# A change to a kernel

A Trainium2 kernel in Tile for eight cores. Each change is traced through the code before it is run; then its result is given, and at the end why.

## The inputs

From the reference program:

~~~python
kernel_name = 'mk_seq_preln_d2_jaxref_r8_9adbea'
~~~

The reference program's inputs, by name, type and shape, before any split over the cores:

~~~text
L0_attn_x: bfloat16 [8, 256, 128]
L0_attn_w_qkv: bfloat16 [384, 128]
L0_attn_w_out: bfloat16 [128, 128]
L0_ffn_w_gate_w: bfloat16 [128, 8]
L0_ffn_w_gate_b: bfloat16 [8]
L0_ffn_W1: bfloat16 [8, 128, 32]
L0_ffn_b1: bfloat16 [8, 32]
L0_ffn_W2: bfloat16 [8, 32, 128]
L0_ffn_b2: bfloat16 [8, 128]
L1_attn_w_kv_down: bfloat16 [128, 128]
L1_attn_w_kv_up: bfloat16 [128, 2048]
L1_attn_w_q: bfloat16 [128, 1024]
L1_attn_w_out: bfloat16 [1024, 128]
L1_ffn_w_in: bfloat16 [512, 128]
L1_ffn_w_out: bfloat16 [128, 256]
L1_ffn_w1: bfloat16 [512, 128]
L1_ffn_w2: bfloat16 [8, 128, 256]
L1_ffn_wg: bfloat16 [2, 128]
L1_ffn_we: bfloat16 [8, 128]
L1_ffn_gb: bfloat16 [2]
L1_ffn_eb: bfloat16 [8]
~~~

## The kernel

This version passes the check below.

~~~python
import ml_dtypes
import numpy as np
import concourse.bass as bass
import concourse.tile as tile
from concourse import bass_isa, mybir
F32 = mybir.dt.float32
BF16 = mybir.dt.bfloat16
I32 = mybir.dt.int32
ALU = mybir.AluOpType
ACT = mybir.ActivationFunctionType
AX = mybir.AxisListType
GROUPS = [list(range(8))]
NEG = -30000.0
def input_shard_spec():
    return {"L0_attn_x": (("core_a", "core_b", "hbm"), None, None)}
def _consts():
    p = np.arange(128)
    ident = np.eye(128)
    keep = (p[:, None] <= p[None, :]).astype(np.float64)
    neg = np.where(p[:, None] <= p[None, :], 0.0, -1e30)
    s = np.arange(256)
    w = np.where(s[:, None] > s[None, :], 1.0, 0.0) + np.where(s[:, None] == s[None, :], -512.0, 0.0)
    w0, w1 = w[0::2], w[1::2]
    bd = np.zeros((128, 16, 9))
    for h in range(16):
        bd[h * 8 : h * 8 + 8, h, :] = 1.0
    jm = np.zeros((128, 4))
    jm[p, (p // 8) % 4] = 1.0
    sel = np.zeros((128, 16))
    sel[p[:48], p[:48] % 16] = 1.0
    negkq = np.where(p[:, None] <= p[None, :], 0.0, NEG)
    parts = [ident, np.eye(128) - 1.0 / 128, jm, bd.reshape(128, 144), keep, neg, w0, w1, negkq, sel]
    names = ["ident", "cen", "jm", "bd", "keep", "neg", "w0", "w1", "negkq", "sel"]
    offs, o = {}, 0
    for n, a in zip(names, parts):
        offs[n] = (o, a.shape[1])
        o += a.shape[1]
    return np.concatenate(parts, 1).astype(ml_dtypes.bfloat16), offs
def bc(ap, axis, n):
    a = ap.unsqueeze(axis)
    shape = list(a.shape)
    shape[axis] = n
    return a.broadcast_to(shape)
def kernel(tc: tile.TileContext, ins: dict, outs: list) -> None:
    nc = tc.nc
    out = outs[0]
    cdata, offs = _consts()
    V, S, P, T = nc.vector, nc.scalar, nc.gpsimd, nc.tensor
    with (
        tc.sbuf_pool(name="cst", bufs=1) as cst,
        tc.sbuf_pool(name="act", bufs=1) as sb,
        tc.sbuf_pool(name="work", bufs=2) as wk,
        tc.psum_pool(name="ps", bufs=5) as psp,
        tc.psum_pool(name="px", bufs=1) as pxp,
        tc.psum_pool(name="pt", bufs=2) as ptp,
    ):
        def ps(shape, name, dtype=F32):
            return psp.tile(shape, dtype, name=name, tag="ps")
        def psx(shape, name, dtype=F32):
            return pxp.tile(shape, dtype, name=name, tag="px")
        def pst(shape, name, dtype=F32):
            return ptp.tile(shape, dtype, name=name, tag="pt")
        def mm(o, l, r, start=True, stop=True):
            return T.matmul(o, l, r, start=start, stop=stop, skip_group_check=True)
        def load(eng, name, shape, src):
            t = cst.tile(shape, BF16, name=name)
            eng.dma_start(out=t[:], in_=src)
            return t
        wz = cst.tile([128, 256], BF16, name="wz")
        V.memset(wz[:], 1.0)
        wps = []
        def warm(n):
            for _ in range(n):
                mm(wps[-1][:], wz[:, 0:128], wz[:])
        blk = lambda a: a.rearrange("(i p) d -> p i d", p=128)
        xb = load(nc.sync, "xb", [128, 2, 128], ins["L0_attn_x"][0, :, :].rearrange("(p i) d -> p i d", i=2))
        cc_dram = nc.inline_tensor(cdata, name="kconsts")
        cb = cst.tile([128, cdata.shape[1]], BF16, name="cb")
        c1 = offs["keep"][0]
        nc.scalar.dma_start(out=cb[:, 0:c1], in_=cc_dram[:, 0:c1])
        wqkv = load(nc.sync, "wqkv", [128, 3, 128], blk(ins["L0_attn_w_qkv"][:, :]))
        nc.scalar.dma_start(out=cb[:, c1:], in_=cc_dram[:, c1:])
        wo0 = load(nc.sync, "wo0", [128, 128], ins["L0_attn_w_out"][:, :])
        wdn = load(nc.sync, "wdn", [128, 128], ins["L1_attn_w_kv_down"][:, :])
        wq = load(nc.sync, "wq", [128, 1024], ins["L1_attn_w_q"][:, :])
        wup = load(nc.sync, "wup", [128, 2048], ins["L1_attn_w_kv_up"][:, :])
        wg0 = load(nc.gpsimd, "wg0", [128, 8], ins["L0_ffn_w_gate_w"][:, :])
        gb0 = load(nc.gpsimd, "gb0", [128, 8], ins["L0_ffn_w_gate_b"][:].unsqueeze(0).broadcast_to([128, 8]))
        w1e = load(nc.gpsimd, "w1e", [128, 8, 32], ins["L0_ffn_W1"][:, :, :].rearrange("e d h -> d e h"))
        w2e = load(nc.gpsimd, "w2e", [128, 2, 128], blk(ins["L0_ffn_W2"][:, :, :].flatten_outer_dims()))
        b1b = load(nc.gpsimd, "b1b", [128, 2], ins["L0_ffn_b1"][:, :].flatten().rearrange("(j p) -> p j", p=128))
        b2e = load(nc.gpsimd, "b2e", [8, 128], ins["L0_ffn_b2"][:, :])
        wo1 = load(nc.sync, "wo1", [128, 8, 128], blk(ins["L1_attn_w_out"][:, :]))
        win = cst.tile([128, 8, 128], BF16, name="win")
        nc.sync.dma_start(out=win[:, 0:4], in_=blk(ins["L1_ffn_w_in"][:, :]))
        nc.sync.dma_start(out=win[:, 4:8], in_=blk(ins["L1_ffn_w1"][:, :]))
        wof = load(nc.sync, "wof", [128, 256], ins["L1_ffn_w_out"][:, :])
        w2f = load(nc.sync, "w2f", [128, 8, 256], ins["L1_ffn_w2"][:, :, :].rearrange("e d h -> d e h"))
        wge = cst.tile([10, 128], BF16, name="wge")
        nc.gpsimd.dma_start(out=wge[0:2], in_=ins["L1_ffn_wg"][:, :])
        nc.gpsimd.dma_start(out=wge[2:10], in_=ins["L1_ffn_we"][:, :])
        b10 = cst.tile([128, 10], BF16, name="b10")
        nc.gpsimd.dma_start(out=b10[:, 0:2], in_=ins["L1_ffn_gb"][:].unsqueeze(0).broadcast_to([128, 2]))
        nc.gpsimd.dma_start(out=b10[:, 2:10], in_=ins["L1_ffn_eb"][:].unsqueeze(0).broadcast_to([128, 8]))
        def c(name):
            o, n = offs[name]
            return cb[:, o : o + n]
        ident = c("ident")
        RSQRT, EXP = "abs_reciprocal_sqrt_and_small", "exp_and_others"
        S.preload_act_table_set(RSQRT)
        eps = cst.tile([128, 1], F32, name="eps")
        V.memset(eps[:], 1e-5)
        ENG = {mybir.EngineType.PE, mybir.EngineType.DVE, mybir.EngineType.Activation, mybir.EngineType.Pool}
        ones = cst.tile([128, 1], BF16, name="ones")
        V.memset(ones[:], 1.0)
        ones32 = cst.tile([128, 1], F32, name="ones32")
        V.memset(ones32[:], 1.0)
        ident32 = cst.tile([128, 128], F32, name="ident32")
        jm = cst.tile([128, 4], F32, name="jm")
        def transposes(dst, srcs, eng, nrow=128):
            n = len(srcs)
            pt = pst([128, 8, 128], "ptr", BF16)
            for i, s_ in enumerate(srcs):
                T.transpose(pt[:, i, 0:nrow], s_, ident[0:nrow, 0:nrow])
            if eng is S:
                S.copy(dst, pt[:, 0:n, 0:nrow])
            else:
                eng.tensor_copy(dst, pt[:, 0:n, 0:nrow])
        def ln_tiles(nm):
            return [sb.tile([128, 2, k], F32, name=n + nm) for n, k in (("st", 6), ("mv", 2), ("rs", 1))]
        def ln_stats(xf, tiles):
            st, mv, rs = tiles
            for i in (0, 1):
                V.bn_stats(st[:, i, :], xf[i])
            for i in range(2):
                V.bn_aggr(mv[:, i, :], st[:, i, :])
            S.activation(rs[:], mv[:, :, 1:2], ACT.Abs_reciprocal_sqrt, bias=eps[:])
        def residual(x, xp, tiles):
            st, mv, rs = tiles
            for i in range(2):
                V.bn_stats(st[:, i, :], xp[i][:])
                S.copy(x[:, 1 - i, :], xp[1 - i][:])
            for i in range(2):
                V.bn_aggr(mv[:, i, :], st[:, i, :])
            S.activation(rs[:], mv[:, :, 1:2], ACT.Abs_reciprocal_sqrt, bias=eps[:])
        def ln_xn(xf, tiles):
            st, mv, rs = tiles
            xn = wk.tile([128, 2, 128], BF16, name="xn")
            for i in range(2):
                V.tensor_scalar(xn[:, i, :], xf[:, i, :], mv[:, i, 0:1], rs[:, i], ALU.subtract, ALU.mult)
            return xn
        def ln_T(xn, nm, split=True):
            xnT = sb.tile([128, 256], BF16, name="xnT_" + nm)
            xnTv = xnT[:].rearrange("d (p i) -> d i p", i=2)
            pts = [ps([128, 128], "ptx", BF16) for i in range(2)]
            for i in range(2):
                T.transpose(pts[i][:], xn[:, i, :], ident)
            for i in range(2):
                if i == 1 and split:
                    S.copy(xnTv[:, i, :], pts[i][:])
                else:
                    V.tensor_copy(xnTv[:, i, :], pts[i][:])
            return xnT
        def raw_logits(xf, x32, lp, w32, W):
            xp = ps([128, 2, 128], "xTp")
            for i in range(2):
                T.transpose(xp[:, i, :], xf[:, i, :], ident32[:])
            S.copy(x32[:], xp[:])
            warm(W)
            for i in range(2):
                mm(lp[:, i, :], x32[:, i, :], w32, i == 0)
        P.tensor_copy(ident32[:], ident)
        b1f = cst.tile([128, 2], F32, name="b1f")
        va = sb.tile([128, 2, 16, 65], BF16, name="va")
        P.memset(va[:, :, :, 64:65], 1.0)
        v1 = sb.tile([128, 2, 16, 9], BF16, name="v1")
        P.memset(v1[:, :, :, 8:9], 1.0)
        wqkvT = cst.tile([128, 3, 128], BF16, name="wqkvT")
        wdo = cst.tile([128, 2, 128], BF16, name="wdo")
        wdT, wo0T = wdo[:, 0], wdo[:, 1]
        wqT = cst.tile([128, 8, 128], BF16, name="wqT")
        wdkT = cst.tile([128, 8, 128], BF16, name="wdkT")
        am = cst.tile([128, 8, 2, 128], BF16, name="am")
        winT = cst.tile([128, 8, 128], BF16, name="winT")
        wofT = cst.tile([128, 2, 128], BF16, name="wofT")
        w2T = cst.tile([128, 2, 8, 128], BF16, name="w2T")
        wgeT = cst.tile([128, 10], BF16, name="wgeT")
        wgec = cst.tile([128, 10], F32, name="wgec")
        wp_w2 = []
        x2h = sb.tile([128, 2, 2, 128], BF16, name="x2h")
        def split_hi_lo(h, x):
            P.tensor_copy(h[:, 0], x[:])
            P.tensor_tensor(h[:, 1], x[:], h[:, 0], ALU.subtract)
        wdv = cst.tile([128, 2, 512], BF16, name="wdv")
        wgc = cst.tile([128, 8], F32, name="wgc")
        with tc.manual_schedule(engines=ENG):
            V.tensor_copy(jm[:], c("jm"))
            wps.append(psx([128, 256], "warm"))
            warm(13)
            wq_pt = pst([128, 3, 128], "ptr3", BF16)
            for i in range(3):
                T.transpose(wq_pt[:, i, :], wqkv[:, i, :], ident)
            warm(3)
            lna = ln_tiles("a0")
            ln_stats([xb[:, 0, :], xb[:, 1, :]], lna)
            S.preload_act_table_set(EXP)
            V.tensor_copy(wqkvT[:], wq_pt[:, 0:3, :])
            xn = ln_xn(xb, lna)
            xnT = ln_T(xn, "a0")
            warm(3)
            qk_ps = ps([128, 2, 256], "qkps")
            for j in (1, 0):
                mm(qk_ps[:, j, :], wqkvT[:, j, :], xnT[:])
            kv_ps = ps([128, 2, 2, 128], "kvps")
            for i in range(2):
                mm(kv_ps[:, i], xnT[:, i * 128 : i * 128 + 128], wqkvT[:, 1:3, :])
            phiT = sb.tile([128, 2, 256], BF16, name="phiT")
            qx = sb.tile([128, 4, 256], BF16, name="qx")
            eqk = sb.tile([128, 2, 256], BF16, name="eqk")
            rq = sb.tile([128, 256], F32, name="rq")
            phik = sb.tile([128, 128], BF16, name="phik")
            ekk = sb.tile([128, 128], BF16, name="ekk")
            S.activation(eqk[:, 1, :], qk_ps[:, 1, :], ACT.Exp)
            S.activation(rq[:], qk_ps[:, 0, :], ACT.Relu, scale=-1.0)
            S.activation(eqk[:, 0, :], rq[:], ACT.Exp, scale=-1.0)
            S.activation(rq[:, 0:128], kv_ps[:, 0, 0, :], ACT.Relu, scale=-1.0)
            S.activation(ekk[:], rq[:, 0:128], ACT.Exp, scale=-1.0)
            S.preload_act_table_set(RSQRT)
            V.tensor_scalar(eqk[:, 1, :], eqk[:, 1, :], 1.0, None, ALU.min)
            for j in (1, 0):
                V.scalar_tensor_tensor(phiT[:, j, :], qk_ps[:, j, :], 0.0, eqk[:, j, :], ALU.max, ALU.add)
            pt_wd = pst([128, 2, 128], "ptw", BF16)
            T.transpose(pt_wd[:, 0, :], wdn[:], ident)
            T.transpose(pt_wd[:, 1, :], wo0[:], ident)
            pt_wq = pst([128, 8, 128], "ptq", BF16)
            for j in range(8):
                T.transpose(pt_wq[:, j, :], wq[:, 128 * j : 128 * j + 128], ident)
            for j in range(4):
                if j == 3:
                    S.activation(qx[:, j, :], phiT[:, 0, :], ACT.Copy, scale=jm[:, j : j + 1])
                else:
                    V.tensor_scalar(qx[:, j, :], phiT[:, 0, :], jm[:, j : j + 1], None, ALU.mult)
            S.copy(v1[:, :, :, 0:8], kv_ps[:, :, 1, :].rearrange("p i (h e) -> p i h e", e=8))
            S.copy(wdo[:], pt_wd[:])
            V.scalar_tensor_tensor(phik[:], kv_ps[:, 0, 0, :], 0.0, ekk[:], ALU.max, ALU.add)
            at0 = sb.tile([128, 2, 16, 128], BF16, name="at0")
            keep = c("keep")
            def wdk(j):
                wp = pst([128, 4, 128], "wdkps")
                for u in range(4):
                    mm(wp[:, u, :], wup[:, 128 * (4 * j + u) : 128 * (4 * j + u) + 128], wdT)
                return wp
            def score(i, g):
                sp = ps([128, 4, 128], "scps")
                r = slice(32 * g, 32 * g + 32)
                mm(sp[:], phiT[r, 1, i * 128 : i * 128 + 128], qx[r, :, i * 128 : i * 128 + 128])
                return sp
            def masked(i, g, sp, how):
                dst = at0[:, i, 4 * g : 4 * g + 4, :]
                if how == "V":
                    V.tensor_tensor(dst, sp[:], bc(keep, 1, 4), ALU.mult)
                elif how == "M":
                    mm(sp[:], ident, bc(c("neg"), 1, 4), False, True)
                    S.activation(dst, sp[:], ACT.Relu)
                else:
                    S.copy(dst, sp[:])
                    P.affine_select(dst, dst, pattern=[[0, 4], [1, 128]], compare_op=ALU.is_ge, fill=0.0, base=0, channel_multiplier=-1)
            warm(5)
            u0 = [score(0, g) for g in range(4)]
            u11, u13 = score(1, 1), score(1, 3)
            masked(0, 0, u0[0], "V")
            masked(0, 1, u0[1], "P")
            masked(0, 2, u0[2], "V")
            masked(0, 3, u0[3], "P")
            V.tensor_copy(wqT[:], pt_wq[:])
            wpk = [wdk(0)]
            u10, u12 = score(1, 0), score(1, 2)
            masked(1, 1, u11, "P")
            masked(1, 3, u13, "P")
            masked(1, 0, u10, "V")
            masked(1, 2, u12, "V")
            P.tensor_copy(b1f[:], b1b[:])
            wpk.append(wdk(1))
            for j in range(2):
                S.copy(wdkT[:, 4 * j : 4 * j + 4, :], wpk[j][:])
            warm(4)
            s_ps = ps([128, 144], "sps")
            mm(s_ps[:], phik[:], v1[:, 0].rearrange("p h e -> p (h e)"))
            sbd = sb.tile([128, 144], BF16, name="sbd")
            V.tensor_tensor(sbd[:], s_ps[:], c("bd"), ALU.mult)
            oT = sb.tile([128, 256], BF16, name="oT")
            den = sb.tile([128, 2, 16], F32, name="den")
            o0 = sb.tile([128, 2, 16, 8], BF16, name="o0")
            def numer(i):
                nps = ps([128, 16, 9], "nps")
                for k, g in enumerate((0, 1, 2, 3) if i == 0 else (1, 3, 0, 2)):
                    for h in range(4 * g, 4 * g + 4):
                        mm(nps[:, h, :], at0[:, i, h, :], v1[:, i, h, :], k == 0 and h == 4 * g, i == 0)
                if i == 1:
                    mm(nps[:].rearrange("p h e -> p (h e)"), phiT[:, 0, 128:256], sbd[:], False, True)
                return nps
            def norm(i, nps):
                V.tensor_scalar(den[:, i], nps[:, :, 8], 1e-6, None, ALU.max)
                V.reciprocal(den[:, i], den[:, i])
                V.tensor_tensor(o0[:, i], nps[:, :, 0:8], bc(den[:, i], 2, 8), ALU.mult)
                pt = ps([128, 128], "pto", BF16)
                T.transpose(pt[:], o0[:, i].rearrange("p h e -> p (h e)"), ident)
                return pt
            def amul(par, j, eng):
                wp = pst([128, 4, 128], "amps")
                b = 64 * par
                for u in range(4):
                    mm(wp[:, u, :], wqT[b : b + 64, 4 * j + u, :], wdkT[b : b + 64, 4 * j + u, :])
                dst = am[:, 4 * j : 4 * j + 4, par, :]
                if eng is S:
                    S.activation(dst, wp[:], ACT.Copy, scale=0.125)
                else:
                    V.tensor_scalar(dst, wp[:], 0.125, None, ALU.mult)
            def dvmul(j, eng):
                wp = pst([128, 512], "wdvps")
                mm(wp[:], wdT, wup[:, 1024 + 512 * j : 1536 + 512 * j])
                if eng is S:
                    S.copy(wdv[:, j, :], wp[:])
                else:
                    V.tensor_copy(wdv[:, j, :], wp[:])
            n0 = numer(0)
            amul(0, 0, S)
            amul(1, 0, S)
            n1 = numer(1)
            gp = ps([128, 8], "gp")
            mm(gp[:], c("cen"), wg0[:])
            S.copy(wgc[:], gp[:])
            warm(3)
            pt0 = norm(0, n0)
            amul(0, 1, S)
            amul(1, 1, S)
            warm(3)
            pt1 = norm(1, n1)
            V.tensor_copy(oT[:, 0:128], pt0[:])
            V.tensor_copy(oT[:, 128:256], pt1[:])
            x1p = [ps([128, 128], "op0") for i in range(2)]
            for i in range(2):
                mm(x1p[i][:], ident, xb[:, i, :], True, False)
            warm(3)
            for i in range(2):
                mm(x1p[i][:], oT[:, i::2], wo0T, False, True)
            wp_win = pst([128, 8, 128], "ptwin", BF16)
            for j in range(8):
                T.transpose(wp_win[:, j, :], win[:, j, :], ident)
            x1 = sb.tile([128, 2, 128], F32, name="x1")
            lnb = ln_tiles("f0")
            residual(x1, x1p, lnb)
            S.preload_act_table_set("gelu_and_others")
            x32 = sb.tile([128, 2, 128], F32, name="x32_f0")
            lp = ps([128, 2, 8], "lgp")
            warm(2)
            xTp = ps([128, 2, 128], "xTp")
            for i in range(2):
                T.transpose(xTp[:, i, :], x1[:, i, :], ident32[:])
            S.copy(x32[:], xTp[:])
            x2p = [ps([128, 128], "f0ps") for i in range(2)]
            for i in range(2):
                mm(x2p[i][:], ident32[:], x1[:, i, :], True, False)
            V.tensor_copy(winT[:], wp_win[:])
            xn = ln_xn(x1, lnb)
            for i in range(2):
                mm(lp[:, i, :], x32[:, i, :], wgc[:], i == 0)
            rs = lnb[2]
            lg = sb.tile([128, 2, 8], F32, name="lg")
            top = sb.tile([128, 2, 8], F32, name="top")
            un = sb.tile([128, 2, 8], BF16, name="un")
            for i in range(2):
                V.scalar_tensor_tensor(lg[:, i, :], lp[:, i, :], rs[:, i], gb0[:], ALU.mult, ALU.add)
            lga = sb.tile([128, 9, 16], F32, name="lga")
            with tc.collective(replica_groups=GROUPS, shared_outs=[lga[:, 0:8, :]], sems=1) as cc:
                (recv,) = cc.sems
                inc = cc.remote_dma_broadcast_einops(lga[:, 0:8, :], lg[:].rearrange("p a b -> p (a b)"), remote_sem=recv, repeat="R p f -> S p R f")
                cc.wait_inc(recv, inc, acquire=[lga[:, 0:8, :]])
            xnT = ln_T(xn, "f0", False)
            for i in range(2):
                V.max(top[:, i, :], lg[:, i, :])
                V.tensor_scalar(un[:, i, :], lg[:, i, :], top[:, i, 1:2], None, ALU.is_lt)
            warm(2)
            h_ps = ps([128, 2, 256], "hps")
            hg = sb.tile([128, 2, 256], BF16, name="hg")
            for j in range(2):
                mm(h_ps[:, j, :], w1e[:, 4 * j : 4 * j + 4, :].rearrange("p e h -> p (e h)"), xnT[:])
            unx = sb.tile([128, 2, 8, 32], BF16, name="unx")
            hm = sb.tile([128, 2, 256], BF16, name="hm")
            sel8 = sb.tile([8, 256], BF16, name="sel8")
            flag = sb.tile([1, 1], F32, name="flag")
            few = sb.tile([1, 8], F32, name="few")
            x2 = sb.tile([128, 2, 128], F32, name="x2")
            lnc = ln_tiles("a1")
            vv = ps([128, 2, 256], "vv")
            v8 = ps([8, 256], "v8")
            def selection():
                for i in range(2):
                    for j in range(2):
                        mm(vv[:, j, :], unx[:, i, 4 * j : 4 * j + 4, :].rearrange("p e h -> p (e h)"), c("w%d" % i), j == 0 and i == 0, i == 1)
                for i in range(2):
                    mm(v8[:], un[:, i, :], c("w%d" % i), i == 0, i == 1)
            S.copy(unx[:, 0], bc(un[:, 0], 2, 32))
            for j in range(2):
                S.activation(hg[:, j, :], h_ps[:, j, :], ACT.Gelu, bias=b1f[:, j : j + 1])
            cnt_ps = pst([1, 8], "cntps")
            for i in range(2):
                mm(cnt_ps[:], ones[:], un[:, i, :], i == 0, i == 1)
            V.tensor_copy(unx[:, 1], bc(un[:, 1], 2, 32))
            V.tensor_scalar(few[:], cnt_ps[:], 128.0, None, ALU.is_lt, ALU.add, accum_out=flag[:])
            selection()
            rv = nc.values_load(flag[0:1, 0:1].bitcast(I32), min_val=0, max_val=2**30)
            with tc.If(rv > 0):
                S.preload_act_table_set(EXP)
                V.tensor_copy(lga[:, 8, :], lg[:].rearrange("p i e -> p (i e)"))
                la = lga[:].rearrange("p r (i e) -> p (r i) e", e=8)
                tpa = sb.tile([128, 18, 8], F32, name="tpa")
                gz = sb.tile([128, 18, 8], F32, name="gz")
                gs = sb.tile([128, 18], F32, name="gs")
                gm = sb.tile([128, 18, 8], F32, name="gm")
                for k in range(18):
                    V.max(tpa[:, k, :], la[:, k, :])
                V.tensor_tensor(gz[:], la, tpa[:, :, 0:1].broadcast_to([128, 18, 8]), ALU.subtract)
                S.activation(gz[:], gz[:], ACT.Exp)
                V.tensor_tensor(gm[:], la, tpa[:, :, 1:2].broadcast_to([128, 18, 8]), ALU.is_ge)
                V.tensor_reduce(gs[:], gz[:], AX.X, ALU.add)
                V.reciprocal(gs[:], gs[:])
                V.tensor_tensor(gm[:], gm[:], gz[:], ALU.mult)
                V.tensor_tensor(gm[:], gm[:], bc(gs[:], 2, 8), ALU.mult)
                dsum = sb.tile([128, 16], F32, name="dsum")
                V.tensor_reduce(dsum[:], gm[:, 0:16, :].rearrange("p (r i) e -> p (i e) r", i=2), AX.X, ALU.add)
                V.tensor_scalar(dsum[:], dsum[:], 1e-6, None, ALU.add)
                V.reciprocal(dsum[:], dsum[:])
                route = sb.tile([128, 16], F32, name="route")
                V.scalar_tensor_tensor(route[:], gm[:, 16:18, :].rearrange("p i e -> p (i e)"), 8.0, dsum[:], ALU.mult, ALU.mult)
                parts = sb.tile([128, 3, 16], BF16, name="parts")
                rest = sb.tile([128, 2, 16], F32, name="rest")
                V.tensor_copy(parts[:, 0, :], route[:])
                V.tensor_tensor(rest[:, 0, :], route[:], parts[:, 0, :], ALU.subtract)
                V.tensor_copy(parts[:, 1, :], rest[:, 0, :])
                V.tensor_tensor(rest[:, 1, :], rest[:, 0, :], parts[:, 1, :], ALU.subtract)
                V.tensor_copy(parts[:, 2, :], rest[:, 1, :])
                rt_ps = pst([48, 128], "rtps", BF16)
                T.transpose(rt_ps[:], parts[:].rearrange("p k c -> p (k c)"), ident)
                rT = sb.tile([48, 128], BF16, name="rT")
                V.tensor_copy(rT[:], rt_ps[:])
                junk = [sb.tile([128, 256], BF16, name="junk%d" % k) for k in range(2)]
                rank = [sb.tile([128, 2, 4], F32, name="rank%d" % k) for k in range(2)]
                for k in range(4):
                    rb = pst([128, 2, 256], "rb")
                    es_ = (2 * (k // 2) + 4 * (k % 2), 2 * (k // 2) + 4 * (k % 2) + 1)
                    for q, e_ in enumerate(es_):
                        for i in range(2):
                            hot = c("sel")[0:48, 8 * i + e_ : 8 * i + e_ + 1].broadcast_to([48, 128])
                            mm(rb[:, q, 128 * i : 128 * i + 128], hot, rT[:], q == 0 and i == 0, True)
                    for q, e_ in enumerate(es_):
                        for i in range(2):
                            r1 = route[:, 8 * i + e_ : 8 * i + e_ + 1]
                            acc = rank[k % 2][:, i, e_ % 4 : e_ % 4 + 1]
                            if k % 2 == 0:
                                V.tensor_scalar(junk[0][:], rb[:, q, :], r1, None, ALU.is_gt, ALU.add, accum_out=acc)
                            else:
                                S.activation(junk[1][:], rb[:, q, :], ACT.Sign, bias=r1, scale=-1.0, accum_out=acc)
                V.scalar_tensor_tensor(un[:, :, 0:4], rank[0][:], 127.5, un[:, :, 0:4], ALU.is_gt, ALU.max)
                V.scalar_tensor_tensor(un[:, :, 4:8], rank[1][:], -0.5, un[:, :, 4:8], ALU.is_lt, ALU.max)
                V.tensor_copy(unx[:], bc(un[:], 3, 32))
                selection()
            S.preload_act_table_set(RSQRT)
            for j in range(2):
                V.scalar_tensor_tensor(hm[:, j, :], vv[:, j, :], -384.0, hg[:, j, :], ALU.is_ge, ALU.mult)
            V.tensor_scalar(sel8[:], v8[:], -384.0, None, ALU.is_ge)
            warm(3)
            for j in range(2):
                for i in range(2):
                    mm(x2p[i][:], hm[:, j, i::2], w2e[:, j, :], False, False)
            for i in range(2):
                mm(x2p[i][:], sel8[:, i::2], b2e[:], False, True)
            wp_w2.append(pst([128, 8, 128], "ptw2", BF16))
            for e_ in range(8):
                T.transpose(wp_w2[0][:, e_, :], w2f[:, e_, 0:128], ident)
            residual(x2, x2p, lnc)
            dvmul(0, S)
            warm(4)
            xn = ln_xn(x2, lnc)
            xnT = ln_T(xn, "a1")
            V.tensor_copy(w2T[:, 0], wp_w2[0][:])
            S.preload_act_table_set(EXP)
            dvmul(1, S)
            split_hi_lo(x2h, x2)
        def ffn_weights(k):
            if k == 0:
                transposes(wgeT[:].unsqueeze(1), [wge[:]], V, nrow=10)
                gp = pst([128, 10], "gp1")
                mm(gp[:], c("cen"), wgeT[:])
                V.tensor_copy(wgec[:], gp[:])
            elif k == 1:
                transposes(w2T[:, 1], [w2f[:, e_, 128:256] for e_ in range(8)], V)
            elif k == 2:
                transposes(wofT[:], [wof[:, 128 * j : 128 * j + 128] for j in range(2)], V)
        gT = sb.tile([128, 16, 256], BF16, name="gT")
        e0 = sb.tile([128, 16, 256], BF16, name="e0")
        e1 = sb.tile([128, 16, 128], BF16, name="e1")
        gmm = []
        def gproj(h2, eng):
            gp_ = ps([128, 2, 256], "gps")
            for u in range(2):
                last = mm(gp_[:, u, :], am[:, h2, u, :], xnT[:])
            gmm.append(last.ins)
            if eng is S:
                S.copy(gT[:, 2 * h2 : 2 * h2 + 2, :], gp_[:])
            else:
                V.tensor_copy(gT[:, 2 * h2 : 2 * h2 + 2, :], gp_[:])
        def causal(a):
            P.affine_select(a, a, pattern=[[0, a.shape[1]], [1, 128]], compare_op=ALU.is_ge, fill=0.0, base=0, channel_multiplier=-1)
        def sc0(h2):
            p0 = ps([128, 2, 256], "t0")
            mm(p0[:], xnT[:, 0:128], gT[:, 2 * h2 : 2 * h2 + 2, :])
            S.activation(e0[:, 2 * h2 : 2 * h2 + 2, :], p0[:], ACT.Exp)
            causal(e0[:, 2 * h2 : 2 * h2 + 2, 0:128])
        def sc1(h4):
            p1 = psx([128, 4, 128], "t1")
            mm(p1[:], xnT[:, 128:256], gT[:, 4 * h4 : 4 * h4 + 4, 128:256])
            S.activation(e1[:, 4 * h4 : 4 * h4 + 4, :], p1[:], ACT.Exp)
            causal(e1[:, 4 * h4 : 4 * h4 + 4, :])
        def vproj(i, u):
            pv = ps([128, 8, 64], "pv")
            mm(pv[:].rearrange("p h d -> p (h d)"), xnT[:, 128 * i : 128 * i + 128], wdv[:, u, :])
            S.copy(va[:, i, 8 * u : 8 * u + 8, 0:64], pv[:])
        yb = sb.tile([128, 2, 16, 64], BF16, name="yb")
        yT = sb.tile([128, 8, 256], BF16, name="yT")
        rden = sb.tile([128, 2, 16], F32, name="rden")
        def pv_(i, h4, alloc=ps):
            yp = alloc([128, 4, 65], "yp")
            for u in range(4):
                h = 4 * h4 + u
                mm(yp[:, u, :], e0[:, h, 128 * i : 128 * i + 128], va[:, 0, h, :], u == 0, i == 0)
                if i == 1:
                    mm(yp[:, u, :], e1[:, h, :], va[:, 1, h, :], False, True)
            V.reciprocal(rden[:, i, 4 * h4 : 4 * h4 + 4], yp[:, :, 64])
            V.tensor_tensor(yb[:, i, 4 * h4 : 4 * h4 + 4, :], yp[:, :, 0:64], bc(rden[:, i, 4 * h4 : 4 * h4 + 4], 2, 64), ALU.mult)
        def ytrans(i, w, eng):
            pt = pst([128, 4, 128], "pty", BF16)
            for j in range(4):
                T.transpose(pt[:, j, :], yb[:, i, 8 * w + 2 * j : 8 * w + 2 * j + 2, :].rearrange("p h d -> p (h d)"), ident)
            dst = yT[:, 4 * w : 4 * w + 4, 128 * i : 128 * i + 128]
            if eng is None:
                last_pt.append(pt)
            elif eng is S:
                S.copy(dst, pt[:])
            else:
                V.tensor_copy(dst, pt[:])
        x3p = [None, None]
        last_pt = []
        def ident_x2(first):
            for i in range(2):
                if first:
                    x3p[i] = ps([128, 128], "op1")
                for k in range(2):
                    mm(x3p[i][:], ident, x2h[:, k, i, :], k == 0, False)
        def outproj1():
            for j in range(4):
                for i in range(2):
                    mm(x3p[i][:], yT[:, j, i::2], wo1[:, j, :], False, False)
        gproj(0, V)
        gproj(1, S)
        vproj(0, 0)
        for h4 in range(4):
            sc0(2 * h4)
            if h4 < 3:
                gproj(2 * h4 + 2, V)
                gproj(2 * h4 + 3, V)
            sc0(2 * h4 + 1)
            sc1(h4)
            with tc.issue_after(gmm[min(2 * h4 + 2, 7)]):
                ffn_weights(h4)
            if h4 == 0:
                vproj(1, 0)
            if h4 == 1:
                vproj(0, 1)
                vproj(1, 1)
            if h4:
                pv_(0, h4 - 1)
                pv_(1, h4 - 1)
            if h4 == 2:
                ytrans(0, 0, S)
                ytrans(1, 0, S)
        with tc.manual_schedule(engines=ENG - {mybir.EngineType.Pool}):
            pv_(0, 3)
            S.preload_act_table_set(RSQRT)
            wps.append(psx([128, 256], "warm2"))
            ident_x2(True)
            pv_(1, 3)
            outproj1()
            ytrans(0, 1, S)
            okd = sb.tile([128, 2, 16], F32, name="okd")
            oks = sb.tile([128, 1], F32, name="oks")
            flag2 = sb.tile([1, 1], I32, name="flag2")
            V.tensor_scalar(okd[:], rden[:], 1e20, None, ALU.is_lt)
            V.scalar_tensor_tensor(okd[:], rden[:], 1e-30, okd[:], ALU.is_gt, ALU.mult, accum_out=oks[:])
            warm(2)
            ok_ps = psx([1, 1], "okps")
            ytrans(1, 1, None)
            mm(ok_ps[:], oks[:], ones32[:])
            V.tensor_copy(yT[:, 4:8, 128:256], last_pt[0][:])
            V.tensor_scalar(flag2[:], ok_ps[:], 4095.5, None, ALU.is_lt)
        wps.append(psx([128, 256], "warm3"))
        x3 = sb.tile([128, 2, 128], F32, name="x3")
        x32f = sb.tile([128, 2, 128], F32, name="x32_f1")
        lp = ps([128, 2, 10], "lgp")
        lnf = ln_tiles("f1")
        def outproj2():
            for j in range(4, 8):
                for i in range(2):
                    mm(x3p[i][:], yT[:, j, i::2], wo1[:, j, :], False, j == 7)
        with tc.manual_schedule(engines=ENG):
            outproj2()
            rv2 = nc.values_load(flag2[0:1, 0:1], min_val=0, max_val=1)
            with tc.If(rv2 > 0):
                S.preload_act_table_set(EXP)
                s0 = sb.tile([128, 16, 256], F32, name="s0")
                s1 = sb.tile([128, 16, 128], F32, name="s1")
                m0 = sb.tile([128, 16, 256], F32, name="m0")
                m1 = sb.tile([128, 16, 128], F32, name="m1")
                for h2 in range(8):
                    p0 = ps([128, 2, 256], "r0")
                    mm(p0[:], xnT[:, 0:128], gT[:, 2 * h2 : 2 * h2 + 2, :], True, False)
                    mm(p0[:, :, 0:128], ident, bc(c("negkq"), 1, 2), False, True)
                    S.copy(s0[:, 2 * h2 : 2 * h2 + 2, :], p0[:])
                for h4 in range(4):
                    p1 = ps([128, 4, 128], "r1")
                    mm(p1[:], xnT[:, 128:256], gT[:, 4 * h4 : 4 * h4 + 4, 128:256], True, False)
                    mm(p1[:], ident, bc(c("negkq"), 1, 4), False, True)
                    V.tensor_copy(s1[:, 4 * h4 : 4 * h4 + 4, :], p1[:])
                flat = lambda t: t[:].rearrange("p a b -> p (a b)")
                P.partition_all_reduce(flat(m0), flat(s0), 128, bass_isa.ReduceOp.max)
                P.partition_all_reduce(flat(m1), flat(s1), 128, bass_isa.ReduceOp.max)
                V.tensor_tensor(m0[:, :, 128:256], m0[:, :, 128:256], m1[:], ALU.max)
                V.tensor_tensor(s0[:], s0[:], m0[:], ALU.subtract)
                V.tensor_tensor(s1[:], s1[:], m0[:, :, 128:256], ALU.subtract)
                S.activation(e0[:], s0[:], ACT.Exp)
                S.activation(e1[:], s1[:], ACT.Exp)
                for i in range(2):
                    for h4 in range(4):
                        pv_(i, h4, ps)
                    for w in range(2):
                        ytrans(i, w, V)
                ident_x2(False)
                outproj1()
                outproj2()
                S.preload_act_table_set(RSQRT)
            warm(3)
            residual(x3, x3p, lnf)
            S.preload_act_table_set("silu_and_others")
            xTp = ps([128, 2, 128], "xTp")
            for i in range(2):
                T.transpose(xTp[:, i, :], x3[:, i, :], ident32[:])
            warm(4)
            S.copy(x32f[:], xTp[:])
            x3h = sb.tile([128, 2, 2, 128], BF16, name="x3h")
            split_hi_lo(x3h, x3)
            xn = ln_xn(x3, lnf)
            xnT = ln_T(xn, "f1")
            for i in range(2):
                mm(lp[:, i, :], x32f[:, i, :], wgec[:], i == 0)
            rs = lnf[2]
            rl = sb.tile([128, 2, 10], F32, name="rl")
            for i in range(2):
                V.scalar_tensor_tensor(rl[:, i, :], lp[:, i, :], rs[:, i], b10[:], ALU.mult, ALU.add)
            dg = sb.tile([128, 2, 1], F32, name="dg")
            V.tensor_tensor(dg[:], rl[:, :, 1:2], rl[:, :, 0:1], ALU.subtract)
            off = sb.tile([128, 2, 2], F32, name="off")
            V.tensor_scalar(off[:, :, 0:1], dg[:], 0.0, NEG, ALU.is_gt, ALU.mult)
            V.tensor_scalar(off[:, :, 1:2], dg[:], 0.0, NEG, ALU.is_le, ALU.mult)
            z9 = sb.tile([128, 2, 9], F32, name="z9")
            V.scalar_tensor_tensor(z9[:, :, 8], dg[:, :, 0], -1.0, dg[:, :, 0], ALU.mult, ALU.min)
            le = sb.tile([128, 2, 2, 4], F32, name="le")
            V.tensor_tensor(le[:], rl[:, :, 2:10].rearrange("p i (g k) -> p i g k", g=2), bc(off[:], 3, 4), ALU.add)
            lv = le[:].rearrange("p i g k -> p i (g k)")
            tp = sb.tile([128, 2, 8], F32, name="tp")
            for i in range(2):
                V.max(tp[:, i, :], lv[:, i, :])
            V.tensor_tensor(z9[:, :, 0:8], lv, tp[:, :, 0:1].broadcast_to([128, 2, 8]), ALU.subtract)
            wse = sb.tile([128, 2, 8], F32, name="wse")
            V.tensor_tensor(wse[:], lv, tp[:, :, 1:2].broadcast_to([128, 2, 8]), ALU.is_ge)
            hh = sb.tile([128, 2, 2, 256], BF16, name="hh")
            ha, hb, sa = [None, None], [None, None], [None, None]
            for w in (1, 0):
                ha[w] = ps([128, 2, 256], "ha")
                hb[w] = ps([128, 2, 256], "hb")
                sa[w] = sb.tile([128, 2, 256], BF16, name="sa%d" % w)
                for u in range(2):
                    mm(ha[w][:, u, :], winT[:, 4 * w + u, :], xnT[:])
                for u in range(2):
                    mm(hb[w][:, u, :], winT[:, 4 * w + 2 + u, :], xnT[:])
            S.activation(sa[1][:], ha[1][:], ACT.Silu)
            V.tensor_tensor(hh[:, 1], hb[1][:], sa[1][:], ALU.mult)
            th = sb.tile([128, 2, 9], F32, name="th")
            S.activation(th[:], z9[:], ACT.Tanh, scale=-0.5)
            S.activation(sa[0][:], ha[0][:], ACT.Silu)
            dn = sb.tile([128, 2, 9], F32, name="dn")
            V.tensor_scalar(dn[:], th[:], 1.0, None, ALU.add)
            V.reciprocal(dn[:], dn[:])
            es = sb.tile([128, 2], F32, name="es")
            V.tensor_reduce(es[:], dn[:, :, 0:8], AX.X, ALU.add)
            V.scalar_tensor_tensor(wse[:], dn[:, :, 0:8], -0.5, wse[:], ALU.add, ALU.mult)
            V.scalar_tensor_tensor(es[:], es[:], -4.0, dn[:, :, 8], ALU.add, ALU.mult)
            V.reciprocal(es[:], es[:])
            V.scalar_tensor_tensor(wse[:], wse[:], 0.5, bc(es[:], 2, 8), ALU.mult, ALU.mult)
            xo = sb.tile([128, 2, 128], BF16, name="xo")
            fp = ps([128, 2, 128], "f1ps")
            for i in range(2):
                for k in range(2):
                    mm(fp[:, i, :], ident, x3h[:, k, i, :], i == 0 and k == 0, False)
            prod = sb.tile([128, 2, 8, 128], BF16, name="prod")
            yps = {}
            for i in range(2):
                for u in range(2):
                    yps[i, u] = ps([128, 4, 128], "yps")
                    for j in range(2):
                        mm(yps[i, u][:], hh[:, 1, j, i::2], w2T[:, j, 4 * u : 4 * u + 4, :], j == 0, j == 1)
            for i in range(2):
                V.tensor_tensor(prod[:, i, 0:4, :], yps[i, 0][:], bc(wse[:, i, 0:4], 2, 128), ALU.mult)
                V.tensor_tensor(prod[:, i, 4, :], yps[i, 1][:, 0, :], wse[:, i, 4:5].broadcast_to([128, 128]), ALU.mult)
                for e_ in range(1, 4):
                    S.activation(prod[:, i, 4 + e_, :], yps[i, 1][:, e_, :], ACT.Copy, scale=wse[:, i, 4 + e_ : 5 + e_])
                if i == 0:
                    V.tensor_tensor(hh[:, 0], hb[0][:], sa[0][:], ALU.mult)
            for i in range(2):
                for e_ in range(8):
                    mm(fp[:, i, :], ident, prod[:, i, e_, :], False, False)
                for j in range(2):
                    mm(fp[:, i, :], hh[:, 0, j, i::2], wofT[:, j, :], False, j == 1)
            S.copy(xo[:, 0, :], fp[:, 0, :])
            V.tensor_copy(xo[:, 1, :], fp[:, 1, :])
        every = sb.tile([128, 8, 256], BF16, name="every")
        with tc.collective(replica_groups=GROUPS, shared_outs=[every[:]], sems=1) as cc:
            (recv,) = cc.sems
            inc = cc.remote_dma_broadcast_einops(every[:], xo[:].rearrange("p a b -> p (a b)"), remote_sem=recv, repeat="R p f -> S p R f")
            cc.wait_inc(recv, inc, acquire=[every[:]])
        nc.sync.dma_start(out=out[:, :, :].rearrange("b (p i) d -> p b (i d)", i=2), in_=every[:])
~~~

## The check

Each version is built for the chip and then run in the instruction-level simulator with its race detector on. The run must end, and the outputs must be finite and agree with the reference within bounds. A version can fail by a data race, a semaphore race, a deadlock, NaN or inf, wrong values, a read of memory that it has not written, or a refusal by the build. The simulator fills memory that was never written with NaN and refuses most reads of bytes that still belong to an earlier tile. Tile gives a tile its slot at its first write; tiles of one tag take their slots in the order in which the code first writes them, while other ready work may be reordered; a deadlock over slots is found when the kernel is built.

## Change 1, to the kernel above

~~~diff
--- before.py
+++ after.py
@@ -225,7 +225,6 @@
             S.activation(eqk[:, 0, :], rq[:], ACT.Exp, scale=-1.0)
             S.activation(rq[:, 0:128], kv_ps[:, 0, 0, :], ACT.Relu, scale=-1.0)
             S.activation(ekk[:], rq[:, 0:128], ACT.Exp, scale=-1.0)
-            S.preload_act_table_set(RSQRT)
             V.tensor_scalar(eqk[:, 1, :], eqk[:, 1, :], 1.0, None, ALU.min)
             for j in (1, 0):
                 V.scalar_tensor_tensor(phiT[:, j, :], qk_ps[:, j, :], 0.0, eqk[:, j, :], ALU.max, ALU.add)
@@ -283,6 +282,7 @@
             wpk.append(wdk(1))
             for j in range(2):
                 S.copy(wdkT[:, 4 * j : 4 * j + 4, :], wpk[j][:])
+            S.preload_act_table_set(RSQRT)
             warm(4)
             s_ps = ps([128, 144], "sps")
             mm(s_ps[:], phik[:], v1[:, 0].rearrange("p h e -> p (h e)"))
@@ -312,7 +312,9 @@
                 for u in range(4):
                     mm(wp[:, u, :], wqT[b : b + 64, 4 * j + u, :], wdkT[b : b + 64, 4 * j + u, :])
                 dst = am[:, 4 * j : 4 * j + 4, par, :]
-                if eng is S:
+                if eng is None:
+                    late.append((dst, wp))
+                elif eng is S:
                     S.activation(dst, wp[:], ACT.Copy, scale=0.125)
                 else:
                     V.tensor_scalar(dst, wp[:], 0.125, None, ALU.mult)
@@ -323,46 +325,41 @@
                     S.copy(wdv[:, j, :], wp[:])
                 else:
                     V.tensor_copy(wdv[:, j, :], wp[:])
+            late = []
             n0 = numer(0)
+            n1 = numer(1)
             amul(0, 0, S)
-            amul(1, 0, S)
-            n1 = numer(1)
             gp = ps([128, 8], "gp")
             mm(gp[:], c("cen"), wg0[:])
             S.copy(wgc[:], gp[:])
-            warm(3)
             pt0 = norm(0, n0)
-            amul(0, 1, S)
-            amul(1, 1, S)
-            warm(3)
+            amul(1, 0, S)
             pt1 = norm(1, n1)
             V.tensor_copy(oT[:, 0:128], pt0[:])
             V.tensor_copy(oT[:, 128:256], pt1[:])
             x1p = [ps([128, 128], "op0") for i in range(2)]
             for i in range(2):
                 mm(x1p[i][:], ident, xb[:, i, :], True, False)
-            warm(3)
+            warm(2)
             for i in range(2):
                 mm(x1p[i][:], oT[:, i::2], wo0T, False, True)
-            wp_win = pst([128, 8, 128], "ptwin", BF16)
-            for j in range(8):
-                T.transpose(wp_win[:, j, :], win[:, j, :], ident)
             x1 = sb.tile([128, 2, 128], F32, name="x1")
             lnb = ln_tiles("f0")
             residual(x1, x1p, lnb)
-            S.preload_act_table_set("gelu_and_others")
             x32 = sb.tile([128, 2, 128], F32, name="x32_f0")
             lp = ps([128, 2, 8], "lgp")
             warm(2)
             xTp = ps([128, 2, 128], "xTp")
             for i in range(2):
                 T.transpose(xTp[:, i, :], x1[:, i, :], ident32[:])
+            amul(0, 1, None)
             S.copy(x32[:], xTp[:])
+            S.preload_act_table_set("gelu_and_others")
             x2p = [ps([128, 128], "f0ps") for i in range(2)]
             for i in range(2):
                 mm(x2p[i][:], ident32[:], x1[:, i, :], True, False)
-            V.tensor_copy(winT[:], wp_win[:])
             xn = ln_xn(x1, lnb)
+            xnT = ln_T(xn, "f0", False)
             for i in range(2):
                 mm(lp[:, i, :], x32[:, i, :], wgc[:], i == 0)
             rs = lnb[2]
@@ -376,7 +373,6 @@
                 (recv,) = cc.sems
                 inc = cc.remote_dma_broadcast_einops(lga[:, 0:8, :], lg[:].rearrange("p a b -> p (a b)"), remote_sem=recv, repeat="R p f -> S p R f")
                 cc.wait_inc(recv, inc, acquire=[lga[:, 0:8, :]])
-            xnT = ln_T(xn, "f0", False)
             for i in range(2):
                 V.max(top[:, i, :], lg[:, i, :])
                 V.tensor_scalar(un[:, i, :], lg[:, i, :], top[:, i, 1:2], None, ALU.is_lt)
@@ -409,6 +405,8 @@
             V.tensor_copy(unx[:, 1], bc(un[:, 1], 2, 32))
             V.tensor_scalar(few[:], cnt_ps[:], 128.0, None, ALU.is_lt, ALU.add, accum_out=flag[:])
             selection()
+            V.tensor_scalar(late[0][0], late[0][1][:], 0.125, None, ALU.mult)
+            amul(1, 1, None)
             rv = nc.values_load(flag[0:1, 0:1].bitcast(I32), min_val=0, max_val=2**30)
             with tc.If(rv > 0):
                 S.preload_act_table_set(EXP)
@@ -469,21 +467,18 @@
             for j in range(2):
                 V.scalar_tensor_tensor(hm[:, j, :], vv[:, j, :], -384.0, hg[:, j, :], ALU.is_ge, ALU.mult)
             V.tensor_scalar(sel8[:], v8[:], -384.0, None, ALU.is_ge)
+            S.activation(late[1][0], late[1][1][:], ACT.Copy, scale=0.125)
             warm(3)
             for j in range(2):
                 for i in range(2):
                     mm(x2p[i][:], hm[:, j, i::2], w2e[:, j, :], False, False)
             for i in range(2):
                 mm(x2p[i][:], sel8[:, i::2], b2e[:], False, True)
-            wp_w2.append(pst([128, 8, 128], "ptw2", BF16))
-            for e_ in range(8):
-                T.transpose(wp_w2[0][:, e_, :], w2f[:, e_, 0:128], ident)
             residual(x2, x2p, lnc)
             dvmul(0, S)
             warm(4)
             xn = ln_xn(x2, lnc)
             xnT = ln_T(xn, "a1")
-            V.tensor_copy(w2T[:, 0], wp_w2[0][:])
             S.preload_act_table_set(EXP)
             dvmul(1, S)
             split_hi_lo(x2h, x2)
@@ -493,9 +488,10 @@
                 gp = pst([128, 10], "gp1")
                 mm(gp[:], c("cen"), wgeT[:])
                 V.tensor_copy(wgec[:], gp[:])
-            elif k == 1:
-                transposes(w2T[:, 1], [w2f[:, e_, 128:256] for e_ in range(8)], V)
-            elif k == 2:
+                transposes(winT[:], [win[:, j, :] for j in range(8)], V)
+            elif k < 3:
+                transposes(w2T[:, k - 1], [w2f[:, e_, 128 * k - 128 : 128 * k] for e_ in range(8)], V)
+            else:
                 transposes(wofT[:], [wof[:, 128 * j : 128 * j + 128] for j in range(2)], V)
         gT = sb.tile([128, 16, 256], BF16, name="gT")
         e0 = sb.tile([128, 16, 256], BF16, name="e0")
@@ -650,16 +646,16 @@
                 S.preload_act_table_set(RSQRT)
             warm(3)
             residual(x3, x3p, lnf)
-            S.preload_act_table_set("silu_and_others")
             xTp = ps([128, 2, 128], "xTp")
             for i in range(2):
                 T.transpose(xTp[:, i, :], x3[:, i, :], ident32[:])
             warm(4)
             S.copy(x32f[:], xTp[:])
+            S.preload_act_table_set("silu_and_others")
             x3h = sb.tile([128, 2, 2, 128], BF16, name="x3h")
             split_hi_lo(x3h, x3)
             xn = ln_xn(x3, lnf)
-            xnT = ln_T(xn, "f1")
+            xnT = ln_T(xn, "f1", False)
             for i in range(2):
                 mm(lp[:, i, :], x32f[:, i, :], wgec[:], i == 0)
             rs = lnf[2]
~~~

### Trace

1. The diff, in its order.
 - The `RSQRT` table preload moves from after `ekk` to after the two `wdkT` copies (ScalarE tables).
 - `amul` gains `eng is None`, which appends `(dst, wp)` to `late`, so the tag "pt" tile stays unread (2 slots).
 - The numerator section is reordered: `n1` comes before `amul(0, 0, S)`, and `amul(1, 0, S)` comes after `norm(0)`. Some `warm` calls go. `wp_win` and its `winT` copy go.
 - The gelu preload moves behind `S.copy(x32...)`; `amul(0, 1, None)` sits before that copy; `ln_T(xn, "f0", False)` moves ahead of the `lp` matmuls (tag "ps", 5 slots).
 - After `selection()`: a VectorE read of `late[0]`, then `amul(1, 1, None)`. After the If: a ScalarE read of `late[1]`. `wp_w2` and its copy go.
 - `ffn_weights`: k=0 adds `winT`, k=1 and 2 do the `w2T` halves, k=3 does `wofT`.
 - The silu preload moves behind `x32f`; `ln_T` f1 gets `split=False`.

2. Tables. Between the old and new `RSQRT` places ScalarE runs `ACT.Copy`, `S.copy` and, only in an unused "M" branch, Relu. The Trainium skill's ScalarE page says that cheap functions such as copy are in every set. The next Abs_reciprocal_sqrt is in `residual(x1, ...)`, after the new preload, and gelu is now loaded after that. The `late[1]` Copy runs under RSQRT. Silu is loaded after the `rs` activation and one copy, and before `S.activation(sa[1][:]...)`. Every function still meets its set.

3. Names and bytes. `late = []` precedes the first `amul` call, and `amul` reads it as a closure variable of `kernel`. `amul(0, 1, None)` appends `am[:, 4:8, 0, :]`; `amul(1, 1, None)` appends `am[:, 4:8, 1, :]`. `late[0][1][:]` is [128,4,128], equal to its destination. Both are scaled by 0.125, as before. VectorE and ScalarE may read fp32 PSUM and write bf16 SBUF. All four quarters of `am` are written before `gproj` reads them in code order, so Tile's tracked dependencies carry it.

4. Tag "pt" up to the If. After `wdkps` 0 and 1, released by the ScalarE `wdkT` copies, the order is amul00, amul10, amul01 (late0), cntps, amul11 (late1).
 - amul00 and amul10 each take a freed slot and are read by ScalarE immediately in its order.
 - late0 needs amul00's slot. Its reader precedes `residual` on ScalarE and waits only for amul00, so PE can pass.
 - cntps takes the other slot, after amul10's reader. It is read by `few` on VectorE.
 - late1 takes a slot after `few` or the `late[0]` read. Both precede it on VectorE, and neither waits for late1.
 No cycle arises here.

5. Does late1, held across the If, starve the If's pt tiles? Inside, `rt_ps` and four `rb` tiles are written, while late1 is read only after the If. One slot is left. rt_ps takes it and is freed by `V.tensor_copy(rT...)`; rb0 is read by VectorE, then freed; rb1 by ScalarE; rb2 by VectorE; rb3 by ScalarE. Each first write on PE waits for readers that stand earlier in code and depend on nothing later.
 A strict ring of slots would instead hand rb0 late1's slot and lock. Slots come from a free pool, and the unchanged second If confirms it: `x3p[0]` and `x3p[1]` hold two of five "ps" slots while 8 `r0`, 4 `r1` and 8 `yp` tiles pass by. A ring could not have passed that build. The suspicion closes on that count.
 After the If, `dvmul(0, S)` needs one slot. The rb slot is free, and late1 is read by ScalarE before that point. `dvmul(1, S)` follows likewise.

6. Tag "ps" around f0. Before the change, first writes ran x1p0, x1p1, xTp, x2p0, x2p1, lp, ptx0, ptx1. Now they run x1p0, x1p1, xTp, x2p0, x2p1, ptx0, ptx1, lp (lp is named early but first written by its matmul). Five are full at x2p1. ptx0 and ptx1 wait for x1p0 and x1p1, released by `residual`'s bn_stats and copies, which are earlier on VectorE and ScalarE. lp needs xTp's slot, freed by `S.copy(x32[:], xTp[:])`, which lp's data needs anyway. The ptx transposes need `ln_xn`, which stands before them on VectorE.
 Then h_ps, vv and v8 need three slots beside x2p0 and x2p1. ptx0, ptx1 and lp are freed by the two copies and the two `lg` operations, all before `V.max`. The count is 2 + 3 = 5, which fits.

7. The reordered numerators. The "ps" order n0, n1, gp, pto0, pto1 is unchanged. PE now waits at n1 for the GpSimd masks before amul00. Those masks depend on ScalarE copies that precede the `wdkT` copies, and on nothing from amul. No cycle.

8. PSUM bits and row tiles. `amul(0, ...)` uses rows 0–63 and `amul(1, ...)` rows 64–127. The Trainium skill's PSUM page warns that row tiles colliding in one bank is an error. Each `wp` is its own tile, and the pools add to 5 + 1 + 2 = 8 banks. A slot passes to the other row tile only after a reader that waited for the earlier matmuls. Each `u` matmul has start=True, which clears bits but not data, and nothing accumulates afterwards. x2p's groups keep their own held banks, so the later `start=False` additions still accumulate.

9. Moved weights. `winT`: `transposes(winT[:], ...)` at k=0 gives 8 blocks of 128, 2 KiB per partition in bf16, one bank. k=1 takes columns 0:128 into `w2T[:, 0]`; k=2 takes 128:256 into `w2T[:, 1]`; k=3 takes two blocks of `wof`. `h4` runs 0..3, so all four run. The `gmm` indices are 2, 4, 6, 7, with list lengths 4, 6, 8, 8 at those moments; all are valid. Readers (`ha`, `hb`, `yps`, `fp`) come in the last manual block.
 At h4=0 the pt order is ptr, gp1, ptr. gp1 waits on the `wgeT` copy, and the second ptr on the first ptr's or gp1's copy, all earlier. The k=3 tile is released by its VectorE copy before two `pty` tiles are needed; only the last of those is held, by `last_pt`, and is read later without needing another pt tile.

10. Did removing `wp_w2` strand a reader? Its only read, `V.tensor_copy(w2T[:, 0], wp_w2[0][:])`, goes with it. The empty list is harmless.

11. f1 `split=False` changes only the copy engine: VectorE copies both halves after `ln_xn` and before `rl`. PE's `lp` comes after the transposes as before. No wait turns back.

12. The collective. `lg` is still written before the broadcast; only `ln_T`'s VectorE copies now precede it. `recv`, `inc` and the acquire are untouched, so no semaphore order changes.

13. Weighing. No operand, byte or count fault emerged. The riskiest new access is `S.activation(late[1][0], late[1][1][:], ...)`, which holds one of two pt slots over the If. It closes because `rt_ps` and each `rb` are read in full before the next one is written. The forecast is a pass, with residual doubt over slot handling at the If.

Verdict before the run: it passes the check (chance of passing: 85 in 100).

### Result

The version deadlocked.

~~~text
concourse.bass_interp.DeadlockException: Deadlock detected!
Tile rtps_552 (needed by I-507, BassTileConditionalBlock from kernel.py::411) is waiting for a slot of tag 'pt' of pool 'pt' (bufs=2); only 1 of that tag's slots is held (by amps_488), but this control-flow block can't start until as many are free as its body uses.
If the tiles on a line above must be live at the same time, raise bufs= for their tag or give some of them another tag.
Core 0, ins I-605, InstLoadActFuncSet from kernel.py::466 deadlocked waiting for instruction I-507, BassTileConditionalBlock from kernel.py::411 to start in instruction I-605
Core 0, ins I-606, InstTensorScalarPtr from kernel.py::468 deadlocked waiting for instruction I-602, InstMatmult from kernel.py::64 to complete in instruction I-606
Core 0, ins I-606, InstTensorScalarPtr from kernel.py::468 deadlocked waiting for instruction I-601, InstMatmult from kernel.py::64 to complete in instruction I-606
Core 0, ins I-606, InstTensorScalarPtr from kernel.py::468 deadlocked waiting for instruction I-507, BassTileConditionalBlock from kernel.py::411 to start in instruction I-606
Core 0, ins I-607, InstTensorScalarPtr from kernel.py::468 deadlocked waiting for instruction I-606, InstTensorScalarPtr from kernel.py::468 to start in instruction I-607
Core 0, ins I-608, InstTensorScalarPtr from kernel.py::469 deadlocked waiting for instruction I-604, InstMatmult from kernel.py::64 to complete in instruction I-608
Core 0, ins I-608, InstTensorScalarPtr from kernel.py::469 deadlocked waiting for instruction I-607, InstTensorScalarPtr from kernel.py::468 to start in instruction I-608
Core 0, ins I-609, InstActivation from kernel.py::470 deadlocked waiting for instruction I-605, InstLoadActFuncSet from kernel.py::466 to start in instruction I-609
Core 0, ins I-610, InstMatmult from kernels/tile_own_9d
~~~

## Trying a fix

I-507 is the first If. It cannot start because `amps_488` holds one of the two "pt" slots and too few are free for its body. The body writes `rt_ps` and four `rb` tiles, so likely both slots are required. `late[0]` is read before the If, so `amps_488` is `late[1]`, written by `amul(1, 1, None)`. The change put its `S.activation` read after the If: the read waits for the block, and the block for the read. Step 5 counted tiles one by one, not at block entry. I-606 to I-608 are followers; I-610 is cut. A repair can empty `late[1]` before the block. Reading it right after `amul(1, 1, None)` keeps `bufs=2` and the eight banks. The other held tile, `last_pt[0]`, is already read before the second If.

~~~diff
--- before.py
+++ after.py
@@ -408,4 +408,5 @@
             V.tensor_scalar(late[0][0], late[0][1][:], 0.125, None, ALU.mult)
             amul(1, 1, None)
+            S.activation(late[1][0], late[1][1][:], ACT.Copy, scale=0.125)
             rv = nc.values_load(flag[0:1, 0:1].bitcast(I32), min_val=0, max_val=2**30)
             with tc.If(rv > 0):
@@ -468,5 +469,4 @@
                 V.scalar_tensor_tensor(hm[:, j, :], vv[:, j, :], -384.0, hg[:, j, :], ALU.is_ge, ALU.mult)
             V.tensor_scalar(sel8[:], v8[:], -384.0, None, ALU.is_ge)
-            S.activation(late[1][0], late[1][1][:], ACT.Copy, scale=0.125)
             warm(3)
             for j in range(2):
~~~

Both late tiles are read before the If, so both "pt" slots are free at its start. ScalarE now waits there for the `amul(1, 1, None)` matmuls, which need only a slot freed by `few` or the `late[0]` read, both earlier on VectorE. Copy runs under the gelu set. The "ps" tiles `x2p`, `vv` and `v8` hold slots there, but this body writes no new "ps" tile. A fault hidden later remains the main doubt. Chance of passing: 89 in 100.

The patched version passed the check.

The run confirms that the block can start once `late[1]` is read before it; it was not run on a chip. The patch cures the fault and keeps the change. The forecast's "need only a slot" is short: the manual order also puts those matmuls behind `selection()` on PE. What it gives up is the late copy: ScalarE does it before the `If`. Writing and reading the tile after the `If` would also leave both slots free at its start.

## Why change 1 failed

The rule that decides the case is in the message: a control-flow block "can't start until as many are free as its body uses". Before the change every "pt" tile written ahead of `tc.If(rv > 0)` also had its reader ahead of it, and `ptw2` was first written after the block, so both slots were free at its start. With one of the two slots held the block did not start, so its body counts as using two.

The build stops while ordering instructions, so no program exists.

The trace in hindsight. Step 5 went wrong. It reached the right tile and asked whether `late1`, held across the `If`, starves the body, then closed it with "One slot is left. rt_ps takes it". That walks the body tile by tile, as though the block could begin with one slot and recycle it.

Its supporting argument, that `x3p[0]` and `x3p[1]` hold two of five "ps" slots at the second `If`, shows that slots are not handed out in a strict ring and that a block can start while some slots of its tag are held. It does not show how many slots the first body needs, and how the builder counts either body is not printed.

The printed code showed the crossing: `amul(1, 1, None)` before `tc.If(rv > 0)`, its reader after `S.preload_act_table_set(RSQRT)`, the same tag inside, `bufs=2`. Step 13 repeats the false closure where it treats the held slot as safe. Step 4 covers the tag only up to the `If`, and its finding holds there: the patched version keeps that order of writes and passes.

To carry over. When a change keeps a tile live across a Tile `If` whose body allocates the same tag, compare the slots left free at the block's start with what the whole body uses. That count need not be the number of new tiles: the second `If` writes 20 new "ps" tiles and starts with at most three of five slots free. But that one free slot could be reused tile by tile inside the body does not settle it.
